# A change to a kernel

A Trainium2 kernel in raw Bass. Each change is traced through the code before it is run; then its result is given, and at the end why.

## The inputs

The reference program's inputs, by name, type and shape:

~~~text
x: float32 [16, 512, 128]
adj: float32 [512, 512]
L0_gnn_Wg0: float32 [128, 128]
L0_gnn_bg0: float32 [128]
L0_gnn_Wg1: float32 [128, 128]
L0_gnn_bg1: float32 [128]
L0_gnn_Wih: float32 [4, 512, 128]
L0_gnn_Whh: float32 [4, 512, 128]
L0_gnn_bih: float32 [4, 512]
L0_gnn_bhh: float32 [4, 512]
L1_gnn_W1: float32 [128, 128]
L1_gnn_b1: float32 [128]
L1_gnn_W2: float32 [128, 128]
L1_gnn_b2: float32 [128]
~~~

## The kernel

This version passes the check below. Parts that the changes do not touch are left out, as marked.

~~~python
from contextlib import ExitStack
import concourse.bass as bass
from concourse import mybir
ALU = mybir.AluOpType
ACT = mybir.ActivationFunctionType
F32 = mybir.dt.float32
U32 = mybir.dt.uint32
I32 = mybir.dt.int32
AX = mybir.AxisListType
P = 128
N = 512
NT = N // P
LS = 16
B = 16
D = 128
GROUPS = B // NT
LB = N // LS
SWEEPS = 36
STEPS = N - 2
DEFLATION_ROUNDS = 3
ROOT_STEPS = 10
LEVELS = [32, 64, 128, 256, 512]
NB = 16
def lstm_shape(p):
    nb = (1, 2, 2, 4)[p - 1]
    return nb, N // p, nb * (N // p), B // nb // 2
def folded(n):
    return P <= n < N
# ... lines 29 to 45 left out
PRODS, ASKS = job_counts()
def program(nc, x, adj, wg0, bg0, wg1, bg1, wih, whh, bih, bhh, w1, b1, w2, b2, out):
    with ExitStack() as ctx:
        def sb(name, shape, dt=F32):
            return ctx.enter_context(nc.sbuf_tensor(name, shape, dt))
        def sem(name):
            return ctx.enter_context(nc.semaphore(name))
        bank = [ctx.enter_context(nc.psum_tensor(f"bank{i}", [P, N], F32)) for i in range(8)]
        lapw = sb("lapw", [P, NT, N + P]); lap = lapw[:, :, 0:N]; pan = lapw[:, :, N:].rearrange("p t (q j s) -> p t q j s", q=4, s=2)
        ident = sb("ident", [P, P]); pick = sb("pick", [P, 32])
        ones = sb("ones", [P, N])
# ... lines 57 to 61 left out
        swap = sb("swap", [P, NT, NB, 2]); panx = sb("panx", [2 * NB, 2, N])
        pair = sb("pair", [P, N, 2]); vyrow = sb("vyrow", [P, N]); scrow = sb("scrow", [P, N]); gated = sb("gated", [P, 2]); inv = sb("inv", [P, 2])
        yz = sb("yz", [P, NT, 32 + 2 * NB]); tz = sb("tz", [P, NT, 1 + 2 * NB]); xn = sb("xn", [P, 4]); sq = sb("sq", [P, 2, NT])
        a1 = sb("a1", [P, NT]); ycol = sb("ycol", [P, NT]); pcol = sb("pcol", [P, NT])
        bm = sb("bm", [P, NT]); ats = sb("ats", [P, NT]); w0 = sb("w0", [P, NT]); jcol = sb("jcol", [P, 3, NT]); xp = sb("xp", [P, 2]); ts = sb("ts", [P, 8])
        tail = sb("tail", [P, N])
        vrow = sb("vrow", [P, N])
        shift = sb("shift", [P, 2])
        junk = sb("junk", [P, N])
        vcols = sb("vcols", [P, NT, N])
        diag_row = sb("diag_row", [P, N])
        off_row = sb("off_row", [P, N])
        tau_row = sb("tau_row", [P, N])
        sc = sb("sc", [P, 32])
        c4 = sb("c4", [P, 32])
# ... lines 77 to 86 left out
        vt, vt2, mix, pole_gap = hid[:, 0:4, :], hid[:, 4:8, :], hid[:, 8:12, :], hid[:, 12:16, :]
        acols, gate_row = mix, vrow
# ... lines 89 to 92 left out
        ltm = sb("ltm", [P, NT, N]); onehot = sb("onehot", [P, NT, N])
# ... lines 94 to 105 left out
        dval = nc.dram_tensor("dval", (N,), F32, kind="Internal").ap()
# ... lines 107 to 119 left out
        dve_link = sem("dve_link")
        pre_ops = sem("pre_ops"); pre_prods = sem("pre_prods"); sqrt_in = sem("sqrt_in"); sqrt_out = sem("sqrt_out")
        a_ready = sem("a_ready"); norm_in = sem("norm_in"); tail_link = sem("tail_link"); tail_in = sem("tail_in"); tail_ps = sem("tail_ps"); v2_ready = sem("v2_ready"); edge_ready = sem("edge_ready"); p_ready = sem("p_ready"); w0_ready = sem("w0_ready"); norm_ps = sem("norm_ps"); norm_root = sem("norm_root"); rowz_ps = sem("rowz_ps")
        y_done = sem("y_done"); x_ready = sem("x_ready"); vy_ps = sem("vy_ps"); vy_saved = sem("vy_saved"); x2_ready = sem("x2_ready"); vp_ps = sem("vp_ps")
        w_ready = sem("w_ready"); w2_ready = sem("w2_ready"); panx_ps = sem("panx_ps"); panx_sb = sem("panx_sb"); update_ps = sem("update_ps"); updated = sem("updated")
# ... lines 125 to 159 left out
        def _(pool):
# ... lines 161 to 168 left out
            def link(ins):
                n[0] += 1
                ins.then_inc(pool_link, 1)
                pool.wait_ge(pool_link, n[0])
# ... lines 173 to 182 left out
            for k in range(STEPS):
                t0 = (k + 1) // P
                pool.wait_ge(a_ready, k + 1)
                if k:
                    pool.wait_ge(tail_ps, k)
                pool.tensor_tensor(sq[:, 0, t0:], acols[:, t0:, k], ltm[:, t0:, k + 1], ALU.mult).then_inc(tail_link, 1)
                linked += 1
                pool.wait_ge(tail_link, linked)
                if t0 == NT - 1:
                    pool.tensor_tensor(xn[:, 2:3], sq[:, 0, t0:], sq[:, 0, t0:], ALU.mult).then_inc(tail_in, 1)
                else:
                    pool.tensor_tensor(sq[:, 1, t0:], sq[:, 0, t0:], sq[:, 0, t0:], ALU.mult).then_inc(tail_link, 1)
                    linked += 1
                    for t in range(t0 + 1, NT - 1):
                        pool.wait_ge(tail_link, linked)
                        pool.tensor_tensor(sq[:, 1, t:t + 1], sq[:, 1, t:t + 1], sq[:, 1, t - 1:t], ALU.add).then_inc(tail_link, 1)
                        linked += 1
                    pool.wait_ge(tail_link, linked)
                    pool.tensor_tensor(xn[:, 2:3], sq[:, 1, NT - 1:], sq[:, 1, NT - 2:NT - 1], ALU.add).then_inc(tail_in, 1)
# ... lines 202 to 217 left out
        def _(act):
# ... lines 219 to 267 left out
            for k in range(STEPS):
                t0, j = (k + 1) // P, k % NB
                T = NT - t0
                act.wait_ge(norm_ps, k + 1)
                act.activation(ts[:, 0:1], bank[0][:, 0:1], ACT.Sqrt).then_inc(norm_root, 1)
                if k:
                    act.wait_ge(w_ready, k)
                    act.activation(swap[:, t0:, (k - 1) % NB, 1], pan[:, t0:, 0, (k - 1) % NB, 0], ACT.Copy).then_inc(w2_ready, 1)
                if j == 0 and k:
                    act.wait_ge(panx_ps, k // NB)
                    act.activation(panx[:, 0, t0 * P:], bank[1][0:2 * NB, t0 * P:], ACT.Copy)
                    act.activation(panx[:, 1, t0 * P:], bank[2][0:2 * NB, t0 * P:], ACT.Copy).then_inc(panx_sb, 1)
                    act.wait_ge(updated, k // NB)
                act.activation(tz[:, t0:, 0], lap[:, t0:, k + 1], ACT.Copy).then_inc(edge_ready, 1)
                act.wait_ge(x_ready, k + 1)
                act.activation(swap[:, t0:, j, 0], vcols[:, t0:, k], ACT.Copy)
                act.activation(pan[:, t0:, :, j, 1], vcols[:, t0:, k].unsqueeze(2).to_broadcast([P, T, 4]), ACT.Copy).then_inc(v2_ready, 1)
                act.wait_ge(p_ready, k + 1)
                act.activation(w0[:, t0:], pcol[:, t0:], ACT.Copy, scale=tau_row[:, k:k + 1]).then_inc(w0_ready, 1)
                act.wait_ge(a_ready, k + 2)
                act.activation(vyrow[:, k:k + 1], bank[3][:, 0:1], ACT.Copy).then_inc(vy_saved, 1)
            act.wait_ge(w_ready, STEPS)
            act.activation(swap[:, NT - 1:, (STEPS - 1) % NB, 1], pan[:, NT - 1:, 0, (STEPS - 1) % NB, 0], ACT.Copy).then_inc(w2_ready, 1)
            act.activation(tz[:, NT - 1:, 0], lap[:, NT - 1:, N - 1], ACT.Copy).then_inc(edge_ready, 1)
            for w in range(SWEEPS):
                act.wait_ge(root_in, 3 * w + 1)
# ... lines 294 to 298 left out
            def copy_vt(lv, n, job, dst):
                act.wait_ge(dc_prods, PRODS[lv, job])
                W = max(n, P)
                for t in range(NT):
                    g = t * P // W * W
                    m = act.activation(dst[:, t, g:g + W], bank[4 + t][:, 0:W], ACT.Copy)
                m.then_inc(vt_copied, 1)
            for lv, n in enumerate(LEVELS):
                F = N if n == N else n if folded(n) else NT * n
# ... lines 308 to 318 left out
                W = max(n, P)
# ... lines 320 to 337 left out
        def _(pe):
# ... lines 339 to 419 left out
            def unit(k):
                return ident[:, (k + 1) % P:(k + 1) % P + 1].to_broadcast([P, P])
            for k in range(STEPS):
                t0, j = (k + 1) // P, k % NB
                T, c0 = NT - t0, t0 * P
                pe.wait_ge(norm_in, 2 * (k + 1))
                pe.matmul(bank[0][:, 0:2], ones[:, 0:P], xn[:, 0:2], start=True, stop=True).then_inc(norm_ps, 1)
                if k:
                    pe.wait_ge(w_ready, k)
                    pe.wait_ge(v2_ready, k)
                if j == 0 and k:
                    pe.wait_ge(w2_ready, k)
                    for t in range(t0, NT):
                        pe.transpose(bank[1][0:2 * NB, t * P:(t + 1) * P], lapw[:, t, N:N + 2 * NB], ident[:])
# ... lines 434 to 436 left out
                    for t in range(t0, NT):
                        pe.matmul(bank[4 + t][:, c0:], panx[:, 0, t * P:(t + 1) * P], panx[:, 1, c0:], start=True, stop=True).then_inc(update_ps, 1)
                    pe.wait_ge(updated, k // NB)
                for t in range(t0, NT):
                    strips = lapw[:, t, c0:].rearrange("p (u q i) -> p u q i", q=4, i=32)
# ... lines 442 to 447 left out
                if k:
                    pe.wait_ge(vy_saved, k)
                pe.wait_ge(tail_in, k + 1)
                pe.matmul(bank[4][:, 0:1], ones[:, 0:P], xn[:, 2:3], start=True, stop=True).then_inc(tail_ps, 1)
                pe.wait_ge(x_ready, k + 1)
                pe.matmul(bank[3][:, 0:1], ones[:, 0:P], xp[:, 0:1], start=True, stop=True).then_inc(vy_ps, 1)
                pe.wait_ge(x2_ready, k + 1)
                pe.matmul(bank[2][:, 4 * NB:4 * NB + 1], ones[:, 0:P], xp[:, 1:2], start=True, stop=True).then_inc(vp_ps, 1)
            j = STEPS % NB
            pe.wait_ge(w_ready, STEPS)
            pe.wait_ge(v2_ready, STEPS)
            pe.matmul(bank[2][:, 0:2 * j], unit(STEPS), lapw[:, NT - 1, N:N + 2 * j], start=True, stop=True).then_inc(rowz_ps, 1)
            pe.wait_ge(diag_in, 1)
            for t in range(NT):
                pe.matmul(bank[0][:, t * P:(t + 1) * P], ones[:, 0:P], diag[:, t, :], start=True, stop=True)
# ... lines 463 to 472 left out
                def spread(seeds, into, job):
                    pe.wait_ge(dc_ops, ASKS[lv, job])
                    w = min(n, P)
                    for t in range(NT):
                        m = pe.matmul(into[:, t * w:(t + 1) * w], mask, seeds[:, t, 0:w], start=True, stop=True)
                    m.then_inc(dc_prods, 1)
                def fold(seeds, into, job):
                    if not folded(n):
                        return spread(seeds, into, job)
                    pe.wait_ge(dc_ops, ASKS[lv, job])
                    win = win128 if n == P else win256
                    top = P - every
                    for u in range(wt):
                        for g in range(groups):
                            m = pe.matmul(into[:, u * P:(u + 1) * P], win[:, top - g * every:top - g * every + P], seeds[:, g * wt + u, 0:P],
                                          start=(g == 0), stop=(g == groups - 1))
                    m.then_inc(dc_prods, 1)
                def move(job):
                    pe.wait_ge(dc_ops, ASKS[lv, job])
                    for mt in range(NT):
                        g = mt // wt * wt
                        for kt in range(g, g + wt):
                            m = pe.matmul(bank[1][:, 4 * mt:4 * mt + 4], ga[:, kt, (mt - g) * P:(mt - g + 1) * P], cols[:, 0:4, kt],
                                          start=(kt == g), stop=(kt == g + wt - 1))
                    m.then_inc(dc_prods, 1)
                def turn(by, src, at):
                    if at:
                        pe.wait_ge(vt_copied, at)
                    for mt in range(NT):
                        g = mt // wt * wt
                        for kt in range(g, g + wt):
                            m = pe.matmul(bank[4 + mt][:, 0:W], by[:, kt, (mt - g) * P:(mt - g + 1) * P], src[:, kt, g * P:g * P + W],
                                          start=(kt == g), stop=(kt == g + wt - 1))
                    m.then_inc(dc_prods, 1)
# ... lines 507 to 559 left out
            def go():
                n[0] += 1
                pe.wait_ge(bt_ops, n[0])
# ... lines 563 to 628 left out
        def _(dve):
            V = nc.vector
            cnt = [0]
            def link(ins):
                cnt[0] += 1
                ins.then_inc(dve_link, 1)
                dve.wait_ge(dve_link, cnt[0])
# ... lines 636 to 650 left out
            for p in range(1, 5):
                nb, nw, cols_, its = lstm_shape(p)
                L = 2 * (p - 1)
                with dve.Fori(0, its) as i:
                    n = [0]
                    def lk(ins):
                        n[0] += 1
                        ins.then_inc(dve_link, 1)
                        dve.wait_ge(dve_link, i * L + (base + n[0]))
# ... lines 660 to 681 left out
            def normalise(G, first, ready, used):
                base = cnt[0]
                with dve.Fori(0, GROUPS) as i:
                    n = [0]
                    def lk(ins):
                        n[0] += 1
                        ins.then_inc(dve_link, 1)
                        dve.wait_ge(dve_link, i * LNL + (base + n[0]))
                    LNL = first(i, lk, n)
# ... lines 691 to 723 left out
            def add_hidden(i, lk, n):
                for j in range(NT):
                    dve.wait_ge(back_ps, 4 * i + (j + 1))
                    r = xs[:, bass.ds(4 * i + j, 1), :, :].rearrange("p b t d -> p (b t d)")
                    V.tensor_tensor(gb[:, j, :], r, bank[j][:], ALU.add).then_inc(back_used, 1)
                dve.wait_ge(back_used, 4 * i + 4)
                return 4 * NT + 2
# ... lines 731 to 791 left out
            V.memset(pair[:], 0.0)
            link(V.memset(scrow[:], 0.0))
            steps = [0]
            def put(ins):
                steps[0] += 1
                ins.then_inc(tri_link, 1)
                return steps[0]
            def after(at):
                dve.wait_ge(tri_link, at)
            bcol_ = pole_gap
            V.tensor_copy(bcol_[:, :, 0], lap[:, :, 0])
            V.tensor_tensor(acols[:, :, 0], lap[:, :, 0], ltm[:, :, 0], ALU.mult).then_inc(a_ready, 1)
            def norms(k):
                t0, e = (k + 1) // P, (k + 1) % P
                a = acols[:, t0:, k]
                dve.wait_ge(a_ready, k + 1)
                V.tensor_tensor(xn[:, 1:2], acols[:, t0, k:k + 1], ident[:, e:e + 1], ALU.mult).then_inc(norm_in, 1)
                V.tensor_tensor_reduce(jcol[:, 0, t0:], a, a, 1.0, 1e-32, ALU.mult, ALU.add, xn[:, 0:1]).then_inc(norm_in, 1)
            norms(0)
            adds = 0
            rowz = 0
            def panel_rows(row, j, T):
                return row[:, 0:2 * j].unsqueeze(1).to_broadcast([P, T, 2 * j])
            def panel_cols(j, t0):
                return swap[:, t0:, 0:j, :].rearrange("p t j s -> p t (j s)")
            for k in range(STEPS):
                t0, j = (k + 1) // P, k % NB
                T, c0 = NT - t0, t0 * P
                v, a_ = vcols[:, t0:, k], acols[:, t0:, k]
# ... lines 821 to 826 left out
                dve.wait_ge(norm_root, k + 1)
                put(V.reciprocal(ts[:, 3:4], ts[:, 0:1]))
                a = put(V.tensor_scalar(ts[:, 1:2], bank[0][:, 1:2], 0.0, 0.5, ALU.is_ge, ALU.subtract))
                after(a)
                a = put(V.tensor_scalar(ts[:, 4:5], ts[:, 3:4], bank[0][:, 0:1], ts[:, 0:1], ALU.mult, ALU.add))
                after(a)
                a = put(V.tensor_tensor(pair[:, k, 0:1], ts[:, 4:5], ts[:, 1:2], ALU.mult))
                b = put(V.scalar_tensor_tensor(pair[:, k, 1:2], ts[:, 4:5], ts[:, 1:2], bank[0][:, 1:2], ALU.mult, ALU.add))
                after(a)
                vdone = put(V.scalar_tensor_tensor(v, onehot[:, t0:, k + 1], pair[:, k, 0:1], a_, ALU.mult, ALU.add))
                after(b)
                put(V.reciprocal(inv[:], pair[:, k, :]))
                dve.wait_ge(y_done, k + 1)
                a = put(V.tensor_tensor(yz[:, t0:, 0:32], bank[1][:, 0:T * 32].rearrange("p (t i) -> p t i", i=32),
                                        pick[:].unsqueeze(1).to_broadcast([P, T, 32]), ALU.mult))
                if j:
                    dve.wait_ge(w2_ready, k)
                    dve.wait_ge(v2_ready, k)
                    a = put(V.tensor_tensor(yz[:, t0:, 32:32 + 2 * j], panel_cols(j, t0), panel_rows(bank[1][:, T * 32:T * 32 + 32], j, T), ALU.mult))
                    rowz += 1
                    dve.wait_ge(rowz_ps, rowz)
                    c = put(V.tensor_tensor(tz[:, t0:, 1:1 + 2 * j], panel_cols(j, t0), panel_rows(bank[2], j, T), ALU.mult))
                after(a)
                y = put(V.tensor_reduce(ycol[:, t0:], yz[:, t0:, 0:32 + 2 * j], AX.X, ALU.add))
                if j:
                    after(c)
                dve.wait_ge(edge_ready, k + 1)
                a1done = put(V.tensor_reduce(a1[:, t0:], tz[:, t0:, 0:1 + 2 * j], AX.X, ALU.add))
                after(max(y, vdone))
                V.tensor_tensor_reduce(jcol[:, 1, t0:], v, ycol[:, t0:], 1.0, 0.0, ALU.mult, ALU.add, xp[:, 0:1]).then_inc(x_ready, 1)
                dve.wait_ge(tail_ps, k + 1)
                g = put(V.tensor_scalar(gate_row[:, k:k + 1], bank[4][:, 0:1], 1e-24, -1.0, ALU.is_gt, ALU.mult))
                after(a1done)
                if k:
                    dve.wait_ge(w0_ready, k)
                p = put(V.scalar_tensor_tensor(pcol[:, t0:], a1[:, t0:], pair[:, k, 0:1], ycol[:, t0:], ALU.mult, ALU.add))
                after(g)
                g = put(V.tensor_scalar(gated[:], inv[:], gate_row[:, k:k + 1], None, ALU.mult))
                after(g)
                V.tensor_tensor(tau_row[:, k:k + 1], gated[:, 0:1], gated[:, 1:2], ALU.mult).then_inc(p_ready, 1)
                b = put(V.scalar_tensor_tensor(bcol_[:, t0:, k + 1], pcol[:, t0:], gated[:, 0:1], a1[:, t0:], ALU.mult, ALU.add))
                dve.wait_ge(p_ready, k + 1)
                c = put(V.tensor_scalar(scrow[:, k:k + 1], tau_row[:, k:k + 1], gated[:, 0:1], -1.0, ALU.mult, ALU.mult))
                after(b)
                b = put(V.tensor_tensor(bm[:, t0:], bcol_[:, t0:, k + 1], ltm[:, t0:, k + 1], ALU.mult))
                after(c)
                c = put(V.scalar_tensor_tensor(ats[:, t0:], a_, scrow[:, k:k + 1], ltm[:, t0:, k + 1], ALU.mult, ALU.mult))
                V.tensor_tensor_reduce(jcol[:, 2, t0:], v, pcol[:, t0:], 0.5, 0.0, ALU.mult, ALU.add, xp[:, 1:2]).then_inc(x2_ready, 1)
                after(c)
                dve.wait_ge(vy_ps, k + 1)
                V.scalar_tensor_tensor(acols[:, t0:, k + 1], ats[:, t0:], bank[3][:, 0:1], bm[:, t0:], ALU.mult, ALU.add).then_inc(a_ready, 1)
                dve.wait_ge(norm_ps, k + 1)
                if k + 1 < STEPS:
                    norms(k + 1)
                dve.wait_ge(vp_ps, k + 1)
                a = put(V.tensor_scalar(ts[:, 6:7], bank[2][:, 4 * NB:4 * NB + 1], tau_row[:, k:k + 1], tau_row[:, k:k + 1], ALU.mult, ALU.mult))
                after(a)
                dve.wait_ge(w0_ready, k + 1)
                V.scalar_tensor_tensor(pan[:, t0:, :, j, 0], v.unsqueeze(2).to_broadcast([P, T, 4]), ts[:, 6:7], w0[:, t0:].unsqueeze(2).to_broadcast([P, T, 4]),
                                       ALU.mult, ALU.subtract).then_inc(w_ready, 1)
            j = STEPS % NB
            dve.wait_ge(rowz_ps, rowz + 1)
            dve.wait_ge(w2_ready, STEPS)
            dve.wait_ge(edge_ready, STEPS + 1)
            after(put(V.tensor_tensor(tz[:, NT - 1:, 1:1 + 2 * j], panel_cols(j, NT - 1), panel_rows(bank[2], j, 1), ALU.mult)))
            after(put(V.tensor_reduce(bcol_[:, NT - 1:, N - 1], tz[:, NT - 1:, 0:1 + 2 * j], AX.X, ALU.add)))
            dve.wait_ge(a_ready, STEPS + 1)
            for t in range(NT):
                V.tensor_tensor_reduce(junk[:, t * P:(t + 1) * P], bcol_[:, t, t * P:(t + 1) * P], ident[:], 1.0, 0.0, ALU.mult, ALU.add, c4[:, t:t + 1])
# ... lines 896 to 898 left out
            for t in range(NT):
                V.tensor_scalar(diag[:, t, :], ident[:], c4[:, t:t + 1], None, ALU.mult)
                m = V.tensor_scalar(wide[:, t, :], ident[:], c4[:, 4 + t:5 + t], None, ALU.mult)
            m.then_inc(diag_in, 1)
            dve.wait_ge(vy_saved, STEPS)
            after(put(V.tensor_tensor(tail[:, 0:STEPS], vyrow[:, 0:STEPS], scrow[:, 0:STEPS], ALU.mult)))
            after(put(V.tensor_tensor(tail[:, 0:STEPS], tail[:, 0:STEPS], pair[:, 0:STEPS, 1], ALU.mult)))
# ... lines 906 to 908 left out
            link(V.tensor_tensor(junk[:, 0:STEPS], pair[:, 0:STEPS, 1], gate_row[:, 0:STEPS], ALU.mult))
            link(V.tensor_tensor(off_row[:, 0:STEPS], off_row[:, 0:STEPS], junk[:, 0:STEPS], ALU.add))
            link(V.tensor_tensor(diag_row[:, 1:STEPS + 1], diag_row[:, 1:STEPS + 1], tail[:, 0:STEPS], ALU.add))
# ... lines 912 to 978 left out
            M = LS - 1
            def mark(ins):
                cnt[0] += 1
                ins.then_inc(dve_link, 1)
                return cnt[0]
            def since(at):
                dve.wait_ge(dve_link, at)
            def L(i, n=1):
                return lq[:, i:i + n]
# ... lines 988 to 1149 left out
            def put(ins):
                cnt[0] += 1
                ins.then_inc(dve_link, 1)
                return cnt[0]
            def after(at):
                dve.wait_ge(dve_link, at)
            def ask(lv, job, ins):
                asked[0] += 1
                assert ASKS[lv, job] == asked[0], (lv, job)
                ins.then_inc(dc_ops, 1)
            def got(lv, job):
                dve.wait_ge(dc_prods, PRODS[lv, job])
            def C(i, t=None):
                return cols[:, i, :] if t is None else cols[:, i, t:t + 1]
            D_, Z_, LIVE, KEY, RHO, TOL = range(6)
            link(V.memset(rows[:], 0.0))
            for lv, n in enumerate(LEVELS):
# ... lines 1167 to 1171 left out
                F = N if n == N else n if folded(n) else NT * n
                FT = NT * n if narrow else N
# ... lines 1174 to 1177 left out
                def mat(tile):
                    if flat:
                        return tile[:, 0, 0:NT * n].rearrange("p (a b j) -> p a b j", b=1, j=n)
                    return tile[:, :, 0:n].rearrange("p (a b) j -> p a b j", b=wt)
                def mat_t(tile, t):
                    return tile[:, 0, t * n:(t + 1) * n] if flat else tile[:, t, 0:n]
                def colb(i):
                    return C(i).rearrange("p (a b) -> p a b", b=wt).unsqueeze(3).to_broadcast([P, groups, wt, n])
                def rowb(row):
                    return row.rearrange("p (a j) -> p a j", j=n).unsqueeze(2).to_broadcast([P, groups, wt, n])
                def row_t(row, t):
                    return row[:, t // wt * n:t // wt * n + n]
                def Q(i, shift=0):
                    return rows[:, i, 1 + shift:1 + shift + F]
                def T(i):
                    return rows[:, i, 1:1 + FT]
                def seed(col, seeds):
                    w = min(n, P)
                    e = em[:, 0, :] if narrow else ident[:]
                    return V.tensor_tensor(seeds[:, :, 0:w], e.unsqueeze(1).to_broadcast([P, NT, w]), C(col).unsqueeze(2).to_broadcast([P, NT, w]), ALU.mult)
                def full(src, dst):
                    k = P // n
                    return V.tensor_tensor(dst[:, :, 0:P].rearrange("p t (k j) -> p t k j", j=n),
                                           src[:, 0, 0:NT * n].rearrange("p (t j) -> p t j", j=n).unsqueeze(2).to_broadcast([P, NT, k, n]),
                                           blk[:, lv, 0:P:n].unsqueeze(1).unsqueeze(3).to_broadcast([P, NT, k, n]), ALU.mult)
# ... lines 1203 to 1219 left out
                def sorted_in(job):
                    got(lv, job)
                    link(V.tensor_copy(cols[:, 0:4, :], bank[1][:, 0:16].rearrange("p (t c) -> p c t", c=4)))
# ... lines 1223 to 1398 left out
                def distances(origin, off, first):
                    if n > P:
                        for t in tiles:
                            m = V.tensor_scalar(mat_t(mix, t), row_t(T(2), t), C(origin, t), C(off, t), ALU.subtract, ALU.subtract)
                        after(put(m))
                        return
                    if first:
                        link(V.tensor_tensor(mat(pole_gap), rowb(T(2)), colb(origin), ALU.subtract))
                    link(V.tensor_tensor(mat(mix), mat(pole_gap), colb(off), ALU.subtract))
                def invert():
                    if n <= P:
                        link(V.reciprocal(mat(mix), mat(mix)))
                        return mix
                    lo, hi = slice(0, n // 2), slice(n // 2, n)
                    link(V.tensor_tensor(dif[:, :, lo], mix[:, :, lo], mix[:, :, hi], ALU.mult))
                    link(V.reciprocal(dif[:, :, lo], dif[:, :, lo]))
                    V.tensor_tensor(pole_gap[:, :, lo], dif[:, :, lo], mix[:, :, hi], ALU.mult)
                    link(V.tensor_tensor(pole_gap[:, :, hi], dif[:, :, lo], mix[:, :, lo], ALU.mult))
                    return pole_gap
# ... lines 1418 to 1558 left out
            def step(ins):
                steps[0] += 1
                ins.then_inc(bt_ops, 1)
            got = [0]
            def result():
                got[0] += 1
                dve.wait_ge(bt_prods, got[0])
# ... lines 1566 to 1621 left out
INPUTS = ['x', 'adj', 'L0_gnn_Wg0', 'L0_gnn_bg0', 'L0_gnn_Wg1', 'L0_gnn_bg1', 'L0_gnn_Wih', 'L0_gnn_Whh', 'L0_gnn_bih', 'L0_gnn_bhh',
          'L1_gnn_W1', 'L1_gnn_b1', 'L1_gnn_W2', 'L1_gnn_b2']
def kernel(**inputs):
# ... lines 1625 to 1629 left out
    for name in INPUTS:
        a = np.ascontiguousarray(inputs[name])
        arrays[f"in_{name}"] = a
        args.append(nc.dram_tensor(f"in_{name}", a.shape, mybir.dt.from_np(a.dtype), kind="ExternalInput").ap())
    args.append(nc.dram_tensor("out_x", (16, 512, 128), F32, kind="ExternalOutput").ap())
# ... lines 1635 to 1638 left out
~~~

## The check

Each version is built for the chip and then run in the instruction-level simulator with its race detector on. The run must end, and the outputs must be finite and agree with the reference within bounds. A version can fail by a data race, a semaphore race, a deadlock, NaN or inf, wrong values, a read of memory that it has not written, or a refusal by the build. The simulator fills memory that was never written with NaN and refuses most reads of bytes that still belong to an earlier tile.

## Change 1, to the kernel above

~~~diff
--- before.py
+++ after.py
@@ -60,10 +60,11 @@
         pidxi = sb("pidxi", [P, 1], I32)
         fence = sb("fence", [P, 1])
         swap = sb("swap", [P, NT, NB, 2]); panx = sb("panx", [2 * NB, 2, N])
-        pair = sb("pair", [P, N, 2]); vyrow = sb("vyrow", [P, N]); scrow = sb("scrow", [P, N]); gated = sb("gated", [P, 2]); inv = sb("inv", [P, 2])
-        yz = sb("yz", [P, NT, 32 + 2 * NB]); tz = sb("tz", [P, NT, 1 + 2 * NB]); xn = sb("xn", [P, 4]); sq = sb("sq", [P, 2, NT])
-        a1 = sb("a1", [P, NT]); ycol = sb("ycol", [P, NT]); pcol = sb("pcol", [P, NT])
-        bm = sb("bm", [P, NT]); ats = sb("ats", [P, NT]); w0 = sb("w0", [P, NT]); jcol = sb("jcol", [P, 3, NT]); xp = sb("xp", [P, 2]); ts = sb("ts", [P, 8])
+        ends_row = sb("ends_row", [P, N, 2]); p_row = sb("p_row", [P, N]); cn_row = sb("cn_row", [P, N])
+        yz = sb("yz", [P, NT, 32 + 2 * NB]); tz = sb("tz", [P, NT, 1 + 2 * NB]);
+        ya = sb("ya", [P, NT, 2]); yam = sb("yam", [P, NT, 2]); pcol = sb("pcol", [P, NT]); nbcol = sb("nbcol", [P, NT]); w0 = sb("w0", [P, NT]); jcol = sb("jcol", [P, 3, NT])
+        al = sb("al", [P, 2]); coef = sb("coef", [P, 5]); root = sb("root", [P, 2]); wts = sb("wts", [P, 5]); th = sb("th", [P, 2]); zy = sb("zy", [P, 2]); xk = sb("xk", [P, 2])
+        xd = sb("xd", [P, 3]); ts = sb("ts", [P, 2])
         tail = sb("tail", [P, N])
         vrow = sb("vrow", [P, N])
         shift = sb("shift", [P, 2])
@@ -85,7 +86,7 @@
         zt = sb("zt", [LB, 4, LS]); pause = sb("pause", [LB, 1]); spare = sb("spare", [LB, 4]); zero = sb("zero", [LB, 1])
         hid = sb("hid", [P, B, N])
         vt, vt2, mix, pole_gap = hid[:, 0:4, :], hid[:, 4:8, :], hid[:, 8:12, :], hid[:, 12:16, :]
-        acols, gate_row = mix, vrow
+        acols = vcols
         xs = sb("xs", [P, B, NT, D]); ga = sb("ga", [P, NT, N]); gb = sb("gb", [P, NT, N])
         wg = sb("wg", [P, 4, D]); bias_rows = sb("bias_rows", [P, 3, N]); bcol = sb("bcol", [P, 2, 4, 4]); b1col = sb("b1col", [P, 1])
         stat = sb("stat", [P, 4, B * NT]); mean = sb("mean", [P, 2 * NT]); sums_ = sb("sums_", [P, 4 * NT]); pausep = sb("pausep", [P, 4])
@@ -119,8 +120,8 @@
         s_in = sem("s_in"); s_const = sem("s_const"); s_pool = sem("s_pool")
         dve_link = sem("dve_link")
         pre_ops = sem("pre_ops"); pre_prods = sem("pre_prods"); sqrt_in = sem("sqrt_in"); sqrt_out = sem("sqrt_out")
-        a_ready = sem("a_ready"); norm_in = sem("norm_in"); tail_link = sem("tail_link"); tail_in = sem("tail_in"); tail_ps = sem("tail_ps"); v2_ready = sem("v2_ready"); edge_ready = sem("edge_ready"); p_ready = sem("p_ready"); w0_ready = sem("w0_ready"); norm_ps = sem("norm_ps"); norm_root = sem("norm_root"); rowz_ps = sem("rowz_ps")
-        y_done = sem("y_done"); x_ready = sem("x_ready"); vy_ps = sem("vy_ps"); vy_saved = sem("vy_saved"); x2_ready = sem("x2_ready"); vp_ps = sem("vp_ps")
+        a_ready = sem("a_ready"); am_ready = sem("am_ready"); al_ready = sem("al_ready"); coef_link = sem("coef_link"); coef_ready = sem("coef_ready"); v2_ready = sem("v2_ready"); edge_ready = sem("edge_ready"); p_ready = sem("p_ready"); w0_ready = sem("w0_ready"); norm_root = sem("norm_root"); rowz_ps = sem("rowz_ps")
+        y_done = sem("y_done"); x_ready = sem("x_ready"); vy_ps = sem("vy_ps"); vy_saved = sem("vy_saved");
         w_ready = sem("w_ready"); w2_ready = sem("w2_ready"); panx_ps = sem("panx_ps"); panx_sb = sem("panx_sb"); update_ps = sem("update_ps"); updated = sem("updated")
         tri_link = sem("tri_link"); diag_in = sem("diag_in"); diag_ps = sem("diag_ps"); s_out = sem("s_out")
         block = ctx.enter_context(nc.Block())
@@ -181,24 +182,28 @@
             pool.memset(spare[:, 0:1], 0.0).then_inc(vt_clear, 1)
             linked = 0
             for k in range(STEPS):
-                t0 = (k + 1) // P
+                t0, j = (k + 1) // P, k % NB
+                T = NT - t0
+                if k == 0:
+                    pool.wait_ge(a_ready, 1)
+                else:
+                    pool.wait_ge(y_done, k)
+                if j == 0 and k:
+                    pool.wait_ge(panx_ps, k // NB)
+                pool.tensor_copy(pan[:, t0:, :, j, 0], onehot[:, t0:, k + 1].unsqueeze(2).to_broadcast([P, T, 4])).then_inc(am_ready, 1)
                 pool.wait_ge(a_ready, k + 1)
-                if k:
-                    pool.wait_ge(tail_ps, k)
-                pool.tensor_tensor(sq[:, 0, t0:], acols[:, t0:, k], ltm[:, t0:, k + 1], ALU.mult).then_inc(tail_link, 1)
-                linked += 1
-                pool.wait_ge(tail_link, linked)
-                if t0 == NT - 1:
-                    pool.tensor_tensor(xn[:, 2:3], sq[:, 0, t0:], sq[:, 0, t0:], ALU.mult).then_inc(tail_in, 1)
-                else:
-                    pool.tensor_tensor(sq[:, 1, t0:], sq[:, 0, t0:], sq[:, 0, t0:], ALU.mult).then_inc(tail_link, 1)
-                    linked += 1
-                    for t in range(t0 + 1, NT - 1):
-                        pool.wait_ge(tail_link, linked)
-                        pool.tensor_tensor(sq[:, 1, t:t + 1], sq[:, 1, t:t + 1], sq[:, 1, t - 1:t], ALU.add).then_inc(tail_link, 1)
-                        linked += 1
-                    pool.wait_ge(tail_link, linked)
-                    pool.tensor_tensor(xn[:, 2:3], sq[:, 1, NT - 1:], sq[:, 1, NT - 2:NT - 1], ALU.add).then_inc(tail_in, 1)
+                pool.tensor_tensor(pan[:, t0:, :, j, 1], acols[:, t0:, k].unsqueeze(2).to_broadcast([P, T, 4]),
+                                   ltm[:, t0:, k + 1].unsqueeze(2).to_broadcast([P, T, 4]), ALU.mult).then_inc(am_ready, 1)
+                pool.wait_ge(al_ready, k + 1)
+                pool.tensor_scalar(coef[:, 0:1], al[:, 0:1], 0.0, 0.5, ALU.is_ge, ALU.subtract).then_inc(coef_ready, 1)
+                pool.tensor_scalar(coef[:, 1:2], al[:, 0:1], al[:, 0:1], al[:, 1:2], ALU.mult, ALU.add).then_inc(coef_link, 1)
+                pool.wait_ge(coef_link, linked + 1)
+                pool.wait_ge(coef_ready, 3 * k + 1)
+                pool.tensor_tensor(coef[:, 2:3], coef[:, 1:2], coef[:, 0:1], ALU.mult).then_inc(coef_ready, 1)
+                pool.tensor_scalar(coef[:, 3:4], al[:, 1:2], 1e-24, 1e37, ALU.is_le, ALU.mult).then_inc(coef_link, 1)
+                linked += 2
+                pool.wait_ge(coef_link, linked)
+                pool.tensor_tensor(coef[:, 4:5], coef[:, 3:4], coef[:, 1:2], ALU.add).then_inc(coef_ready, 1)
             pool.memset(spare[:, 1:2], 0.0).then_inc(rot_used, 1)
             pool.memset(spare[:, 2:3], 0.0).then_inc(rot_used, 1)
             for w in range(SWEEPS):
@@ -267,27 +272,28 @@
             act.activation(disrow[:], degrow[:], ACT.Sqrt).then_inc(sqrt_out, 1)
             for k in range(STEPS):
                 t0, j = (k + 1) // P, k % NB
-                T = NT - t0
-                act.wait_ge(norm_ps, k + 1)
-                act.activation(ts[:, 0:1], bank[0][:, 0:1], ACT.Sqrt).then_inc(norm_root, 1)
-                if k:
-                    act.wait_ge(w_ready, k)
-                    act.activation(swap[:, t0:, (k - 1) % NB, 1], pan[:, t0:, 0, (k - 1) % NB, 0], ACT.Copy).then_inc(w2_ready, 1)
                 if j == 0 and k:
                     act.wait_ge(panx_ps, k // NB)
                     act.activation(panx[:, 0, t0 * P:], bank[1][0:2 * NB, t0 * P:], ACT.Copy)
                     act.activation(panx[:, 1, t0 * P:], bank[2][0:2 * NB, t0 * P:], ACT.Copy).then_inc(panx_sb, 1)
                     act.wait_ge(updated, k // NB)
+                if k == 0:
+                    act.wait_ge(a_ready, 1)
                 act.activation(tz[:, t0:, 0], lap[:, t0:, k + 1], ACT.Copy).then_inc(edge_ready, 1)
-                act.wait_ge(x_ready, k + 1)
-                act.activation(swap[:, t0:, j, 0], vcols[:, t0:, k], ACT.Copy)
-                act.activation(pan[:, t0:, :, j, 1], vcols[:, t0:, k].unsqueeze(2).to_broadcast([P, T, 4]), ACT.Copy).then_inc(v2_ready, 1)
-                act.wait_ge(p_ready, k + 1)
-                act.activation(w0[:, t0:], pcol[:, t0:], ACT.Copy, scale=tau_row[:, k:k + 1]).then_inc(w0_ready, 1)
-                act.wait_ge(a_ready, k + 2)
-                act.activation(vyrow[:, k:k + 1], bank[3][:, 0:1], ACT.Copy).then_inc(vy_saved, 1)
-            act.wait_ge(w_ready, STEPS)
-            act.activation(swap[:, NT - 1:, (STEPS - 1) % NB, 1], pan[:, NT - 1:, 0, (STEPS - 1) % NB, 0], ACT.Copy).then_inc(w2_ready, 1)
+                act.wait_ge(am_ready, 2 * k + 2)
+                act.activation(swap[:, t0:, j, 0], pan[:, t0:, 0, j, 1], ACT.Copy).then_inc(v2_ready, 1)
+                act.wait_ge(al_ready, k + 1)
+                act.activation(root[:, 0:1], al[:, 0:1], ACT.Sqrt, scale=al[:, 0:1], bias=al[:, 1:2]).then_inc(norm_root, 1)
+                act.wait_ge(norm_root, 2 * k + 1)
+                act.wait_ge(coef_ready, 3 * k + 1)
+                act.activation(root[:, 1:2], coef[:, 0:1], ACT.Copy, scale=root[:, 0:1]).then_inc(norm_root, 1)
+                act.wait_ge(p_ready, 2 * k + 2)
+                act.activation(w0[:, t0:], pcol[:, t0:], ACT.Copy, scale=th[:, 0:1]).then_inc(w0_ready, 1)
+                act.activation(p_row[:, k:k + 1], wts[:, 0:1], ACT.Copy)
+                act.activation(tau_row[:, k:k + 1], th[:, 0:1], ACT.Copy)
+                act.wait_ge(w_ready, k + 1)
+                act.activation(swap[:, t0:, j, 1], pan[:, t0:, 0, j, 0], ACT.Copy).then_inc(w2_ready, 1)
+                act.activation(ends_row[:, k, :], bank[3][:, 0:3:2], ACT.Copy).then_inc(vy_saved, 1)
             act.activation(tz[:, NT - 1:, 0], lap[:, NT - 1:, N - 1], ACT.Copy).then_inc(edge_ready, 1)
             for w in range(SWEEPS):
                 act.wait_ge(root_in, 3 * w + 1)
@@ -422,13 +428,11 @@
             for k in range(STEPS):
                 t0, j = (k + 1) // P, k % NB
                 T, c0 = NT - t0, t0 * P
-                pe.wait_ge(norm_in, 2 * (k + 1))
-                pe.matmul(bank[0][:, 0:2], ones[:, 0:P], xn[:, 0:2], start=True, stop=True).then_inc(norm_ps, 1)
                 if k:
                     pe.wait_ge(w_ready, k)
-                    pe.wait_ge(v2_ready, k)
                 if j == 0 and k:
                     pe.wait_ge(w2_ready, k)
+                    pe.wait_ge(v2_ready, k)
                     for t in range(t0, NT):
                         pe.transpose(bank[1][0:2 * NB, t * P:(t + 1) * P], lapw[:, t, N:N + 2 * NB], ident[:])
                         m = pe.transpose(bank[2][0:2 * NB, t * P:(t + 1) * P], swap[:, t, :, :].rearrange("p j s -> p (j s)"), ident[:])
@@ -437,6 +441,8 @@
                     for t in range(t0, NT):
                         pe.matmul(bank[4 + t][:, c0:], panx[:, 0, t * P:(t + 1) * P], panx[:, 1, c0:], start=True, stop=True).then_inc(update_ps, 1)
                     pe.wait_ge(updated, k // NB)
+                pe.wait_ge(a_ready, k + 1)
+                pe.wait_ge(am_ready, 2 * k + 2)
                 for t in range(t0, NT):
                     strips = lapw[:, t, c0:].rearrange("p (u q i) -> p u q i", q=4, i=32)
                     for q in range(4):
@@ -447,15 +453,10 @@
                     pe.matmul(bank[2][:, 0:2 * j], unit(k), lapw[:, t0, N:N + 2 * j], start=True, stop=True).then_inc(rowz_ps, 1)
                 if k:
                     pe.wait_ge(vy_saved, k)
-                pe.wait_ge(tail_in, k + 1)
-                pe.matmul(bank[4][:, 0:1], ones[:, 0:P], xn[:, 2:3], start=True, stop=True).then_inc(tail_ps, 1)
-                pe.wait_ge(x_ready, k + 1)
-                pe.matmul(bank[3][:, 0:1], ones[:, 0:P], xp[:, 0:1], start=True, stop=True).then_inc(vy_ps, 1)
-                pe.wait_ge(x2_ready, k + 1)
-                pe.matmul(bank[2][:, 4 * NB:4 * NB + 1], ones[:, 0:P], xp[:, 1:2], start=True, stop=True).then_inc(vp_ps, 1)
+                pe.wait_ge(x_ready, 2 * k + 2)
+                pe.matmul(bank[3][:, 0:3], ones[:, 0:P], xd[:], start=True, stop=True).then_inc(vy_ps, 1)
             j = STEPS % NB
             pe.wait_ge(w_ready, STEPS)
-            pe.wait_ge(v2_ready, STEPS)
             pe.matmul(bank[2][:, 0:2 * j], unit(STEPS), lapw[:, NT - 1, N:N + 2 * j], start=True, stop=True).then_inc(rowz_ps, 1)
             pe.wait_ge(diag_in, 1)
             for t in range(NT):
@@ -789,8 +790,9 @@
                 link(V.tensor_tensor(pick[:], pick[:], ident[:, 32 * q:32 * q + 32], ALU.add))
             V.memset(lapw[:, :, N:], 0.0)
             V.memset(swap[:], 0.0)
-            V.memset(pair[:], 0.0)
-            link(V.memset(scrow[:], 0.0))
+            V.memset(p_row[:], 0.0)
+            V.memset(wts[:, 1:2], 2.0)
+            link(V.memset(wts[:, 3:4], 1.0))
             steps = [0]
             def put(ins):
                 steps[0] += 1
@@ -798,16 +800,8 @@
                 return steps[0]
             def after(at):
                 dve.wait_ge(tri_link, at)
-            bcol_ = pole_gap
-            V.tensor_copy(bcol_[:, :, 0], lap[:, :, 0])
+            V.tensor_tensor(c4[:, 8:9], lap[:, 0, 0:1], ident[:, 0:1], ALU.mult)
             V.tensor_tensor(acols[:, :, 0], lap[:, :, 0], ltm[:, :, 0], ALU.mult).then_inc(a_ready, 1)
-            def norms(k):
-                t0, e = (k + 1) // P, (k + 1) % P
-                a = acols[:, t0:, k]
-                dve.wait_ge(a_ready, k + 1)
-                V.tensor_tensor(xn[:, 1:2], acols[:, t0, k:k + 1], ident[:, e:e + 1], ALU.mult).then_inc(norm_in, 1)
-                V.tensor_tensor_reduce(jcol[:, 0, t0:], a, a, 1.0, 1e-32, ALU.mult, ALU.add, xn[:, 0:1]).then_inc(norm_in, 1)
-            norms(0)
             adds = 0
             rowz = 0
             def panel_rows(row, j, T):
@@ -816,99 +810,105 @@
                 return swap[:, t0:, 0:j, :].rearrange("p t j s -> p t (j s)")
             for k in range(STEPS):
                 t0, j = (k + 1) // P, k % NB
-                T, c0 = NT - t0, t0 * P
-                v, a_ = vcols[:, t0:, k], acols[:, t0:, k]
+                T, c0, e = NT - t0, t0 * P, (k + 1) % P
+                a_, here = acols[:, t0:, k], T * 32 + 2 * j
                 if j == 0 and k:
                     for t in range(t0, NT):
                         adds += 1
                         dve.wait_ge(update_ps, adds)
                         m = V.tensor_tensor(lap[:, t, c0:], lap[:, t, c0:], bank[4 + t][:, c0:], ALU.add)
                     m.then_inc(updated, 1)
-                dve.wait_ge(norm_root, k + 1)
-                put(V.reciprocal(ts[:, 3:4], ts[:, 0:1]))
-                a = put(V.tensor_scalar(ts[:, 1:2], bank[0][:, 1:2], 0.0, 0.5, ALU.is_ge, ALU.subtract))
-                after(a)
-                a = put(V.tensor_scalar(ts[:, 4:5], ts[:, 3:4], bank[0][:, 0:1], ts[:, 0:1], ALU.mult, ALU.add))
-                after(a)
-                a = put(V.tensor_tensor(pair[:, k, 0:1], ts[:, 4:5], ts[:, 1:2], ALU.mult))
-                b = put(V.scalar_tensor_tensor(pair[:, k, 1:2], ts[:, 4:5], ts[:, 1:2], bank[0][:, 1:2], ALU.mult, ALU.add))
-                after(a)
-                vdone = put(V.scalar_tensor_tensor(v, onehot[:, t0:, k + 1], pair[:, k, 0:1], a_, ALU.mult, ALU.add))
-                after(b)
-                put(V.reciprocal(inv[:], pair[:, k, :]))
                 dve.wait_ge(y_done, k + 1)
+                V.tensor_scalar(al[:], bank[1][:, here:here + 2], 1e-36, None, ALU.add).then_inc(al_ready, 1)
                 a = put(V.tensor_tensor(yz[:, t0:, 0:32], bank[1][:, 0:T * 32].rearrange("p (t i) -> p t i", i=32),
                                         pick[:].unsqueeze(1).to_broadcast([P, T, 32]), ALU.mult))
                 if j:
                     dve.wait_ge(w2_ready, k)
-                    dve.wait_ge(v2_ready, k)
                     a = put(V.tensor_tensor(yz[:, t0:, 32:32 + 2 * j], panel_cols(j, t0), panel_rows(bank[1][:, T * 32:T * 32 + 32], j, T), ALU.mult))
+                after(a)
+                y = put(V.tensor_reduce(ya[:, t0:, 1], yz[:, t0:, 0:32 + 2 * j], AX.X, ALU.add))
+                dve.wait_ge(edge_ready, k + 1)
+                if j:
                     rowz += 1
                     dve.wait_ge(rowz_ps, rowz)
-                    c = put(V.tensor_tensor(tz[:, t0:, 1:1 + 2 * j], panel_cols(j, t0), panel_rows(bank[2], j, T), ALU.mult))
-                after(a)
-                y = put(V.tensor_reduce(ycol[:, t0:], yz[:, t0:, 0:32 + 2 * j], AX.X, ALU.add))
-                if j:
-                    after(c)
-                dve.wait_ge(edge_ready, k + 1)
-                a1done = put(V.tensor_reduce(a1[:, t0:], tz[:, t0:, 0:1 + 2 * j], AX.X, ALU.add))
-                after(max(y, vdone))
-                V.tensor_tensor_reduce(jcol[:, 1, t0:], v, ycol[:, t0:], 1.0, 0.0, ALU.mult, ALU.add, xp[:, 0:1]).then_inc(x_ready, 1)
-                dve.wait_ge(tail_ps, k + 1)
-                g = put(V.tensor_scalar(gate_row[:, k:k + 1], bank[4][:, 0:1], 1e-24, -1.0, ALU.is_gt, ALU.mult))
+                    after(put(V.tensor_tensor(tz[:, t0:, 1:1 + 2 * j], panel_cols(j, t0), panel_rows(bank[2], j, T), ALU.mult)))
+                a1done = put(V.tensor_reduce(ya[:, t0:, 0], tz[:, t0:, 0:1 + 2 * j], AX.X, ALU.add))
+                after(y)
+                V.tensor_tensor_reduce(jcol[:, 0, t0:], a_, ya[:, t0:, 1], 1.0, 0.0, ALU.mult, ALU.add, xd[:, 2:3]).then_inc(x_ready, 1)
+                dve.wait_ge(norm_root, 2 * k + 1)
+                r = put(V.reciprocal(ts[:, 0:1], root[:, 0:1]))
                 after(a1done)
+                V.tensor_tensor(xd[:, 0:2], ya[:, t0, :], ident[:, e:e + 1].to_broadcast([P, 2]), ALU.mult).then_inc(x_ready, 1)
+                dve.wait_ge(norm_root, 2 * k + 2)
+                dve.wait_ge(coef_ready, 3 * k + 2)
+                after(r)
+                p = put(V.tensor_scalar(wts[:, 0:1], ts[:, 0:1], coef[:, 2:3], root[:, 1:2], ALU.mult, ALU.add))
+                dve.wait_ge(coef_ready, 3 * k + 3)
+                c = put(V.reciprocal(cn_row[:, k:k + 1], coef[:, 4:5]))
+                after(p)
+                q = put(V.tensor_scalar(ts[:, 1:2], al[:, 0:1], wts[:, 0:1], coef[:, 4:5], ALU.mult, ALU.add))
+                m = put(V.tensor_tensor(yam[:, t0:, :], ya[:, t0:, :], ltm[:, t0:, k + 1].unsqueeze(2).to_broadcast([P, T, 2]), ALU.mult))
+                after(c)
+                g = put(V.tensor_tensor(wts[:, 2:5:2], wts[:, 0:1].to_broadcast([P, 2]), cn_row[:, k:k + 1].to_broadcast([P, 2]), ALU.mult))
+                after(q)
+                V.reciprocal(th[:, 0:1], ts[:, 1:2]).then_inc(p_ready, 1)
+                after(m)
                 if k:
                     dve.wait_ge(w0_ready, k)
-                p = put(V.scalar_tensor_tensor(pcol[:, t0:], a1[:, t0:], pair[:, k, 0:1], ycol[:, t0:], ALU.mult, ALU.add))
+                V.scalar_tensor_tensor(pcol[:, t0:], yam[:, t0:, 0], wts[:, 0:1], yam[:, t0:, 1], ALU.mult, ALU.add).then_inc(p_ready, 1)
+                dve.wait_ge(p_ready, 2 * k + 1)
+                h = put(V.tensor_scalar(th[:, 1:2], th[:, 0:1], th[:, 0:1], wts[:, 0:1], ALU.mult, ALU.mult))
+                dve.wait_ge(p_ready, 2 * k + 2)
                 after(g)
-                g = put(V.tensor_scalar(gated[:], inv[:], gate_row[:, k:k + 1], None, ALU.mult))
-                after(g)
-                V.tensor_tensor(tau_row[:, k:k + 1], gated[:, 0:1], gated[:, 1:2], ALU.mult).then_inc(p_ready, 1)
-                b = put(V.scalar_tensor_tensor(bcol_[:, t0:, k + 1], pcol[:, t0:], gated[:, 0:1], a1[:, t0:], ALU.mult, ALU.add))
-                dve.wait_ge(p_ready, k + 1)
-                c = put(V.tensor_scalar(scrow[:, k:k + 1], tau_row[:, k:k + 1], gated[:, 0:1], -1.0, ALU.mult, ALU.mult))
-                after(b)
-                b = put(V.tensor_tensor(bm[:, t0:], bcol_[:, t0:, k + 1], ltm[:, t0:, k + 1], ALU.mult))
-                after(c)
-                c = put(V.scalar_tensor_tensor(ats[:, t0:], a_, scrow[:, k:k + 1], ltm[:, t0:, k + 1], ALU.mult, ALU.mult))
-                V.tensor_tensor_reduce(jcol[:, 2, t0:], v, pcol[:, t0:], 0.5, 0.0, ALU.mult, ALU.add, xp[:, 1:2]).then_inc(x2_ready, 1)
-                after(c)
+                b = put(V.scalar_tensor_tensor(nbcol[:, t0:], pcol[:, t0:], wts[:, 4:5], yam[:, t0:, 0], ALU.mult, ALU.subtract))
                 dve.wait_ge(vy_ps, k + 1)
-                V.scalar_tensor_tensor(acols[:, t0:, k + 1], ats[:, t0:], bank[3][:, 0:1], bm[:, t0:], ALU.mult, ALU.add).then_inc(a_ready, 1)
-                dve.wait_ge(norm_ps, k + 1)
-                if k + 1 < STEPS:
-                    norms(k + 1)
-                dve.wait_ge(vp_ps, k + 1)
-                a = put(V.tensor_scalar(ts[:, 6:7], bank[2][:, 4 * NB:4 * NB + 1], tau_row[:, k:k + 1], tau_row[:, k:k + 1], ALU.mult, ALU.mult))
-                after(a)
+                V.tensor_tensor_reduce(jcol[:, 1, 0:2], bank[3][:, 1:3], wts[:, 3:5], 1.0, 0.0, ALU.mult, ALU.add, zy[:, 0:1])
+                z = put(V.tensor_tensor_reduce(jcol[:, 2, 0:3], bank[3][:, 0:3], wts[:, 0:3], 0.5, 0.0, ALU.mult, ALU.add, zy[:, 1:2]))
+                after(max(z, h, b))
+                x = put(V.tensor_tensor(xk[:], zy[:], th[:], ALU.mult))
+                after(x)
+                am = pan[:, t0:, 0, j, 1]
+                V.scalar_tensor_tensor(acols[:, t0:, k + 1], am, xk[:, 0:1], nbcol[:, t0:], ALU.mult, ALU.subtract).then_inc(a_ready, 1)
                 dve.wait_ge(w0_ready, k + 1)
-                V.scalar_tensor_tensor(pan[:, t0:, :, j, 0], v.unsqueeze(2).to_broadcast([P, T, 4]), ts[:, 6:7], w0[:, t0:].unsqueeze(2).to_broadcast([P, T, 4]),
+                V.scalar_tensor_tensor(pan[:, t0:, :, j, 0], am.unsqueeze(2).to_broadcast([P, T, 4]), xk[:, 1:2], w0[:, t0:].unsqueeze(2).to_broadcast([P, T, 4]),
                                        ALU.mult, ALU.subtract).then_inc(w_ready, 1)
             j = STEPS % NB
             dve.wait_ge(rowz_ps, rowz + 1)
             dve.wait_ge(w2_ready, STEPS)
             dve.wait_ge(edge_ready, STEPS + 1)
             after(put(V.tensor_tensor(tz[:, NT - 1:, 1:1 + 2 * j], panel_cols(j, NT - 1), panel_rows(bank[2], j, 1), ALU.mult)))
-            after(put(V.tensor_reduce(bcol_[:, NT - 1:, N - 1], tz[:, NT - 1:, 0:1 + 2 * j], AX.X, ALU.add)))
+            after(put(V.tensor_reduce(ya[:, NT - 1, 0:1], tz[:, NT - 1, 0:1 + 2 * j], AX.X, ALU.add)))
+            V.tensor_tensor(c4[:, 9:10], ya[:, NT - 1, 0:1], ident[:, P - 1:P], ALU.mult)
             dve.wait_ge(a_ready, STEPS + 1)
             for t in range(NT):
-                V.tensor_tensor_reduce(junk[:, t * P:(t + 1) * P], bcol_[:, t, t * P:(t + 1) * P], ident[:], 1.0, 0.0, ALU.mult, ALU.add, c4[:, t:t + 1])
                 lo = 1 if t == 0 else 0
                 m = V.tensor_tensor_reduce(tail[:, t * P:(t + 1) * P - lo], acols[:, t, t * P - 1 + lo:(t + 1) * P - 1], ident[:, lo:], 1.0, 0.0, ALU.mult, ALU.add, c4[:, 4 + t:5 + t])
             after(put(m))
-            for t in range(NT):
-                V.tensor_scalar(diag[:, t, :], ident[:], c4[:, t:t + 1], None, ALU.mult)
+            V.memset(diag[:], 0.0)
+            for t in range(NT):
                 m = V.tensor_scalar(wide[:, t, :], ident[:], c4[:, 4 + t:5 + t], None, ALU.mult)
-            m.then_inc(diag_in, 1)
+            after(put(m))
+            V.tensor_copy(diag[:, 0, 0:1], c4[:, 8:9])
+            V.tensor_copy(diag[:, NT - 1, P - 1:P], c4[:, 9:10]).then_inc(diag_in, 1)
             dve.wait_ge(vy_saved, STEPS)
-            after(put(V.tensor_tensor(tail[:, 0:STEPS], vyrow[:, 0:STEPS], scrow[:, 0:STEPS], ALU.mult)))
-            after(put(V.tensor_tensor(tail[:, 0:STEPS], tail[:, 0:STEPS], pair[:, 0:STEPS, 1], ALU.mult)))
+            use, live_ = slice(0, STEPS), junk[:, 0:STEPS]
+            after(put(V.tensor_scalar(live_, cn_row[:, use], 1e-30, None, ALU.is_gt)))
+            after(put(V.tensor_tensor(vrow[:, use], cn_row[:, use], ends_row[:, use, 1], ALU.mult)))
             dve.wait_ge(diag_ps, 1)
             link(V.tensor_copy(diag_row[:], bank[0][:]))
             link(V.tensor_copy(off_row[:, 0:N - 1], bank[1][:, 1:N]))
-            link(V.tensor_tensor(junk[:, 0:STEPS], pair[:, 0:STEPS, 1], gate_row[:, 0:STEPS], ALU.mult))
-            link(V.tensor_tensor(off_row[:, 0:STEPS], off_row[:, 0:STEPS], junk[:, 0:STEPS], ALU.add))
-            link(V.tensor_tensor(diag_row[:, 1:STEPS + 1], diag_row[:, 1:STEPS + 1], tail[:, 0:STEPS], ALU.add))
+            link(V.tensor_tensor(tail[:, use], off_row[:, use], live_, ALU.mult))
+            link(V.tensor_tensor(off_row[:, use], off_row[:, use], tail[:, use], ALU.subtract))
+            link(V.tensor_tensor(tail[:, use], p_row[:, use], live_, ALU.mult))
+            link(V.tensor_tensor(off_row[:, use], off_row[:, use], tail[:, use], ALU.subtract))
+            link(V.tensor_scalar(live_, live_, -1.0, 1.0, ALU.mult, ALU.add))
+            link(V.tensor_tensor(tail[:, use], ends_row[:, use, 0], live_, ALU.mult))
+            link(V.tensor_tensor(diag_row[:, 1:STEPS + 1], vrow[:, use], tail[:, use], ALU.add))
+            for t in range(NT):
+                lo = 1 if t == 0 else 0
+                band = slice(t * P - 1 + lo, (t + 1) * P - 1)
+                link(V.tensor_tensor(tail[:, t * P:(t + 1) * P - lo], ident[:, lo:], p_row[:, band], ALU.mult))
+                link(V.tensor_tensor(vcols[:, t, band], vcols[:, t, band], tail[:, t * P:(t + 1) * P - lo], ALU.add))
             link(V.tensor_scalar(tail[:], diag_row[:], 1.0, None, ALU.add))
             V.tensor_reduce(sc[:, 0:1], tail[:], AX.X, ALU.max, apply_absolute_value=True)
             link(V.tensor_reduce(sc[:, 1:2], off_row[:], AX.X, ALU.max, apply_absolute_value=True))
~~~

### Trace

**1. Hunks in order.**
- Allocations: `pair`, `vyrow`, `scrow`, `gated`, `inv`, `xn`, `sq`, `a1`, `ycol`, `bm`, `ats`, `xp` go. `ends_row`, `p_row`, `cn_row`, `ya`, `yam`, `nbcol`, `al`, `coef`, `root`, `wts`, `th`, `zy`, `xk`, `xd` come. The large rows balance (8 KiB against 8 KiB per partition).
- `acols` becomes `vcols` instead of `mix`.
- Semaphores: the norm, tail and vp families go; `am_ready`, `al_ready`, `coef_link`, `coef_ready` come.
- Pool: writes `pan` slot j (e and masked a), then `coef`.
- ACT: `root`, `swap`, `w0`, `p_row`, `tau_row`, `ends_row`.
- PE: one three-column product in bank 3 replaces those in banks 0, 4, 3 and 2.
- DVE: new step body, diagonal and off-diagonal assembly, and a late `vcols` correction.

**2. Mathematics of one step.** Does dropping the head of v keep the reduction? Slot j holds `onehot` and `a*ltm`, so the strip product yields `al` = (alpha, tail²) at `here = T*32 + 2*j`. At j=15 that is offsets 30 and 31 of the 32 panel columns. The y matmul itself is partly left out, but its strips span T+1 blocks and the passing code already reads the panel block.
`root0 = sqrt(alpha²+tail²)`, and `wts0 = coef2/root0 + root1 = ±norm = p`. Then `ts1 = alpha*p + norm²`, which is p·v0, so `th0` is tau.
Next column: `nb = (p*a1+y)*p*cn - a1 = y/p`, and `xk0 = tau*(ye + aAa*p*cn) = tau*vᵀy/p`. The result `am*xk0 - nb` equals the old formula on rows below k+1.
Panel: `0.5*(p*a1e + 2*ye + p*cn*aAa)*tau²*p = 0.5*tau²*vᵀAv`, as before. Only rows past k+1 are needed later, so `am` suffices. The algebra agrees.

**3. Small tail.** At tail² ≤ 1e-24, `coef4` is about 1e37, so `cn` and `th0` are about 1e-37, a normal fp32. `th1` underflows to 0. `xk` vanishes and `acols` becomes +`yam0`, the unreflected column. With a=0, `root0` is about 1e-18 and its reciprocal is finite. No NaN arises here.

**4. Pool and the panel.** Can Pool overwrite a slot still being read? For k=1, `pool.wait_ge(y_done, k)` follows the strip product of step 0; the row product there reads only columns below 2j. At k=16, step 15's row product reads columns 0..29, slot 0 included, but `pool.wait_ge(panx_ps, k // NB)` follows later transposes on the same PE. TensorE completes matmuls in program order by the Trainium skill's TensorE page. ACT's reads of old slots precede those transposes through `w2_ready` and `v2_ready`. Closed, with panx_ps's increment itself left out.
DVE later writes `pan[..., j, 0]` only after `y_done` k+1, and PE had waited on `am_ready` 2k+2, so onehot is consumed first.

**5. Pool's own chain.** `coef0` raises coef_ready to 3k+1 and is waited on. `coef1` raises coef_link to linked+1 and is waited on before `coef2`. `coef3` reaches linked+2 before `coef4`. At k=0: 1, 2, 3; at k=509: 1528, 1529, 1530. Could coef4 meet the wait meant for coef2? The GPSIMD page warns that cores run ahead, but each core serves instructions in order and completion joins all eight, so coef2 completes first. All operands are per partition, so stale cross-core reads do not arise. All are SBUF, so Pool's lack of PSUM access is respected.

**6. ACT against DVE.** `al` is rewritten at step k+1 only after DVE waited on norm_root 2k+2 and coef_ready 3k+3, covering all readers on ACT and Pool; DVE's own reader q is covered by `after(q)`. `th0` is rewritten before `wait_ge(w0_ready, k)`: is ACT's `tau_row` copy of the previous step still reading it? DVE has already waited on norm_root 2k+1 of this step, which ACT issues after that copy, and ScalarE is strict FIFO. The same covers `wts0` and `p_row`. `tz[..., 0]` is rewritten after ACT waited on w_ready k, when DVE's reduction is done. `w0` follows the same wait.
`swap` slot j-1: DVE waits on `w2_ready` k, and the am copy is earlier on ACT, so the removed `v2_ready` wait is not missed.

**7. DVE read-after-write.** The vector page says the pipeline drain does not protect these. `al` to `ts1`: norm_root transitively covers al_ready. `wts0` to q: `after(p)`. `wts[2:5:2]`: `after(g)` before b and z. `th0` to h: p_ready 2k+1. `pcol` to b: p_ready 2k+2. `zy0` carries no increment, but z follows it and `after(max(z, h, b))` waits on z. `xk`: `after(x)`. `acols` k: y_done through PE's `a_ready` wait. Each gap has a wait.

**8. PSUM.** Bank 3: DVE's two reads precede `w_ready`; ACT reads after w_ready k+1; PE rewrites after vy_saved and after DVE's next x_ready. There is no simultaneous access. Each reduction has one PSUM input. Bank 1's next product waits on w_ready k. Bank 2's row product is read before w_ready. At a panel edge PE waits on `updated` before continuing, and old uses of bank 4's tail are gone.

**9. Cycle check.** At k=16: w_ready/w2_ready → transposes → ACT `panx_sb` → update products → DVE `updated` → ACT edge; Pool follows panx_ps, then am_ready → y → al → coef/root → x → vy → a_ready. No edge runs back. The end waits, edge_ready 511 and a_ready 511, are both reached.

**10. Assembly.** `off = alpha - live*alpha - live*p`. `diag_row[1:511]` is `cn*aAa` for live steps, else a1e; the corners come from c4 columns 8 and 9, and `after(put(m))` precedes their copies. `p_row` is zeroed, so band 383..510 reads a written element. The `vcols` bands exist: column k is written from tile k//P up, and tile t's band starts at t*P-1. The correction follows diag_ps, after c4 took the raw alphas.

**11. Open places.** Column 510 of `vcols` now holds the last coupling, where it formerly stayed at its initial value. The initial clearing of `vcols` and `tau_row`, and the back-transformation, are in left-out lines; a zero tau there would make it harmless. Whether any clearing is ordered with the now earlier column-0 write is likewise not printed.

**12. Weighing.** No printed line gives a fault. The riskiest new access is Pool's early onehot write into `pan`, closed by `pool.wait_ge(panx_ps, k // NB)` and the y_done wait. The remaining doubt lies in column 510 and the unseen initialisation. The forecast is that the version passes.

Verdict before the run: it passes the check (chance of passing: 77 in 100).

### Result

The version passed the check. It also gave the right result on a Trainium2 chip.

## Why change 1 passed

A near version failed with a data race:

~~~text
RaceCondition: Single-core race (core 0)
WRITE(lapw) without proper synchronization with prior op READ(lapw) which is Activation instruction #420, but this WRITE is only synchronized with Activation instructions through #419.
Prior Instruction I-9965 : ACT Activation out=[dt.float32@tz_set:[[132, 128], [33, 4]]] in=[dt.float32@lapw_set+1:[[2560, 128], [640, 4]], 0, 1, 0] func=ActivationFunctionType.Copy  update:S[edge_ready]++1
[cut]
~~~

From that version to this one:

~~~diff
--- before.py
+++ after.py
@@ -278,4 +278,6 @@
                     act.activation(panx[:, 1, t0 * P:], bank[2][0:2 * NB, t0 * P:], ACT.Copy).then_inc(panx_sb, 1)
                     act.wait_ge(updated, k // NB)
+                if k == 0:
+                    act.wait_ge(a_ready, 1)
                 act.activation(tz[:, t0:, 0], lap[:, t0:, k + 1], ACT.Copy).then_inc(edge_ready, 1)
                 act.wait_ge(am_ready, 2 * k + 2)
~~~

The weakest place is ACT's first read of the Laplacian, `act.activation(tz[:, t0:, 0], lap[:, t0:, k + 1], ACT.Copy)` at k=0. The old kernel guarded it with `act.wait_ge(norm_ps, k + 1)`: PE's `norm_ps` came after `norm_in`, and so after DVE's `a_ready`. The change drops that wait. At k=0 its other ACT waits in the step come after the copy, and `panx_ps` and `updated` are waited on only at later panel edges.

The replacement is `if k == 0:` with `act.wait_ge(a_ready, 1)`. DVE raises `a_ready` on the product that reads `lap[:, :, 0]`, after the setup writes.

The near version lacks exactly these two lines. Its message names the read: I-9965, `lapw_set+1`, four tiles 640 apart, so column 1 at k=0. The unordered WRITE(lapw) is cut. It is likely a DVE setup write to `lap` in left-out lines. Pool's panel write also waits only for `a_ready` 1, so the added wait would not order it against this read, and its columns are disjoint. Later `lap` updates follow `edge_ready`.

The deciding rule comes from the message and from a skill page: engines run in parallel and need a semaphore between conflicting accesses.

The trace in hindsight. The forecast was right, but no step tested the deciding wait: step 9 names ACT's edge copy only at k=16, and step 12 chose Pool's onehot write as the riskiest access.

Step 1 is false in "the norm, tail and vp families go": `norm_root` stays, and ACT now raises it twice a step. What matters is that `norm_ps` went, and no step listed what it had guarded at k=0.

Steps 4 and 11 rested partly on left-out lines (the `panx_ps` increment, the clearing of `vcols` and `tau_row`). The simulator pass settles those doubts for the check. The right result on the chip shows the values came out there; it does not prove every ordering.

To carry over. When a rewrite removes a semaphore wait, list every later access on that engine that it ordered, the first loop trip's reads of setup data included, and find the new wait for each.
